# A change to a kernel

A Trainium2 kernel in raw Bass. Each change is traced through the code before it is run; then its result is given, and at the end why.

## The kernel

This version passes the check below. Parts that the changes do not touch are left out, as marked.

~~~python
from contextlib import ExitStack
import concourse.bass as bass
from concourse import mybir
F32 = mybir.dt.float32
F32R = mybir.dt.float32r
U32 = mybir.dt.uint32
ALU = mybir.AluOpType
ACT = mybir.ActivationFunctionType
AX_X = mybir.AxisListType.X
P = 128
BANK = 512
LN_EPS = 1e-5
# ... lines 13 to 16 left out
        self.B, self.N, self.D = x.shape
        self.M, self.C = ctx.shape[1], ctx.shape[2]
        self.TT = self.N // P
        self.T = self.B * self.TT
        self.DC = self.D // P
        self.CC = self.C // P
        self.H = 16
        self.DH0 = self.D // self.H
        self.KT0 = (self.M + self.N) // P
# ... lines 26 to 32 left out
class Norm:
    STEPS = 3
    def __init__(self, nc, tiles, stats, mv, work):
        self.nc, self.tiles, self.stats, self.mv, self.work = nc, tiles, stats, mv, work
    def statistics(self, dve, rows, eps):
# ... lines 38 to 44 left out
        var, guess, half, tmp = (self.work[:, i, 0:n] for i in range(4))
# ... lines 46 to 52 left out
        for _ in range(self.STEPS):
# ... lines 54 to 57 left out
            nc.vector.scalar_tensor_tensor(out=guess, in0=tmp, scalar=1.5, in1=guess, op0=ALU.add, op1=ALU.mult)
            dve.drain()
        self.rstd = guess
    def apply(self, out, row, t):
        return self.nc.vector.tensor_scalar(out, row, self.mv[:, t, 0:1], self.work[:, 1, t:t + 1],
                                            ALU.subtract, ALU.mult)
def layer0(nc, s, g, bank, wide, dram):
    T, H, DH, N, D = s.TT, s.H, s.DH0, s.N, s.D
    ST = 64
    K_SCORE, M_ROW = 3 * DH, 3 * DH
# ... lines 68 to 81 stand in the diff
        b_out = sb("b_out", [P, D])
        b_in = sb("b_in", [P, 1])
        w1 = sb("w1", [P, 8])
        b1 = sb("b1", [P, 8])
        w2 = sb("w2", [P, 8])
        b2 = sb("b2", [P, 1])
        ctx_sb = sb("ctx_sb", [P, T, 2 * D])
        xn = sb("xn", [P, T, D])
# ... lines 90 to 102 stand in the diff
        s_in = sb("s_in", [P, N])
        x_bias = sb("x_bias", [P, T, D])
        stats = sb("stats", [P, T, 6])
        mv = sb("mv", [P, T, 2])
        work = sb("work", [P, 4, T])
        norm = Norm(nc, T, stats, mv, work)
        loaded = sem("l0_weights_loaded")
        filled = sem("l0_constants_filled")
        with nc.Block() as block:
# ... lines 112 to 118 stand in the diff
                                 dram["w_in"].rearrange("(c p) n -> p c n", p=P)).then_inc(loaded, 16)
                    rows = slice(half * s.FM, (half + 1) * s.FM)
                    sp.dma_start(w_out[rows, :], dram["w_out"]).then_inc(loaded, 16)
                    sp.dma_start(b_in[rows, :], dram["b_in"].unsqueeze(1)).then_inc(loaded, 16)
                    for dst, src in ((w1, "w1"), (b1, "b1"), (w2, "w2")):
                        sp.dma_start(dst[rows, :], dram[src][:, 8 * half:8 * half + 8]).then_inc(loaded, 16)
                sp.dma_start(b2[0:s.FM, :], dram["b2"].unsqueeze(1)).then_inc(loaded, 16)
                sp.dma_start(b_out[:], dram["b_out"].partition_broadcast(P)).then_inc(loaded, 16)
                sp.wait_ge(loaded, 16 * 17)
            @block.gpsimd
            def _(pool):
# ... lines 130 to 135 stand in the diff
                nc.gpsimd.memset(k_stack[:, :, :, M_ROW:M_ROW + 1], 1.0)
        with nc.Block() as block:
            @block.vector
            def _(dve):
                nc.vector.tensor_scalar(b_proj[:], b_proj[:], g["gates"][:, 0:1], None, ALU.mult)
                nc.vector.tensor_scalar(b_out[:], b_out[:], g["gates"][:, 1:2], None, ALU.mult)
# ... lines 142 to 151 left out
        dup = sem("l0_dup")
        tr_psum = sem("l0_tr_psum")
        tr_act = sem("l0_tr_act")
        tr_dve = sem("l0_tr_dve")
# ... lines 156 to 168 stand in the diff
        xT2_psum = sem("l0_xT2_psum")
        xT2_act = sem("l0_xT2_act")
        xT2_dve = sem("l0_xT2_dve")
        sin_psum = sem("l0_sin_psum")
        sin_ready = sem("l0_sin_ready")
        unit_ready = sem("l0_unit_ready")
# ... lines 175 to 182 stand in the diff
        def key_source(kt):
            return k_stack[:, kt % 2]
        for b in range(s.B):
            x_b = g["x"][:, b * T:(b + 1) * T, :]
            with nc.Block() as block:
                @block.sync
                def _(sp):
                    sp.dma_start(ctx_sb[:], dram["ctx"][b].rearrange("(t p) n -> p t n", p=P)).then_inc(ctx_ready, 16)
                @block.vector
# ... lines 192 to 201 stand in the diff
                        src = src.rearrange("p (h d) -> p h d", h=H)
                        nc.vector.tensor_copy(dst[:, :, 0:DH].bitcast(F32R), src)
                        dve.drain()
                        return nc.vector.tensor_tensor(dst[:, :, DH:2 * DH], src, dst[:, :, 0:DH], ALU.subtract)
                    def split_queries(src, dst):
                        src = src.rearrange("p (h d) -> p h d", h=H)
                        nc.vector.tensor_copy(dst[:, :, 0:DH].bitcast(F32R), src)
                        dve.drain()
                        return nc.vector.tensor_tensor(dst[:, :, 2 * DH:3 * DH], src, dst[:, :, 0:DH], ALU.subtract)
# ... lines 211 to 214 left out
                    for t in range(NCTX):
                        if t >= 2:
                            dve.wait_ge(tr_psum, b * NI + t - 1)
                        split_keys(ctx_sb[:, t, 0:D], key_source(t)).then_inc(split, 1)
                        if t >= 1:
                            evacuate(t - 1)
                    evacuate(NCTX - 1)
                    dve.wait_ge(xT_psum, 2 * b + 2)
                    nc.vector.tensor_copy(xT[:, 1, :], bank(3)).then_inc(xT_dve, 1)
# ... lines 224 to 237 stand in the diff
                    pool.wait_ge(ctx_ready, 16 * (b + 1))
                    for t in range(NCTX):
                        pool.wait_ge(split, b * (NCTX + T) + t + 1)
                        nc.gpsimd.tensor_copy(key_source(t)[:, :, 2 * DH:3 * DH], key_source(t)[:, :, 0:DH]).then_inc(dup, 1)
                        nc.gpsimd.tensor_copy(v_ones[:, t, :, 0:DH],
                                              ctx_sb[:, t, D:2 * D].rearrange("p (h d) -> p h d", h=H))
                    for t in range(T):
                        pool.wait_ge(split, b * (NCTX + T) + NCTX + t + 1)
                        nc.gpsimd.tensor_copy(q_stack[:, t, :, DH:2 * DH], q_stack[:, t, :, 0:DH])
                        ks = key_source(NCTX + t)
                        pool.drain()
                        nc.gpsimd.tensor_copy(ks[:, :, 2 * DH:3 * DH], ks[:, :, 0:DH]).then_inc(dup, 1)
# ... lines 250 to 259 stand in the diff
                        evacuate(t)
                    act.wait_ge(xT_psum, 2 * b + 1)
                    nc.scalar.activation(xT[:, 0, :], bank(2), ACT.Copy).then_inc(xT_act, 1)
                    for t in range(T):
                        act.wait_ge(v_psum, b * T + t + 1)
                        nc.scalar.activation(v_ones[:, NCTX + t, :, 0:DH],
# ... lines 266 to 284 stand in the diff
                        last.then_inc(tr_psum, 1)
                    for t in range(NCTX):
                        pe.wait_ge(dup, b * (NCTX + T) + t + 1)
                        transposes(t)
                    pe.wait_ge(xn_ready, (b + 1) * T)
                    for c in range(s.DC):
                        for t in range(T):
                            last = nc.tensor.transpose(bank(2 + c)[:, t * P:(t + 1) * P],
                                                       xn[:, t, c * P:(c + 1) * P], g["ident"][:])
# ... lines 294 to 296 left out
                    for t in range(T + 1):
                        if t < T:
                            if t >= 2:
                                pe.wait_ge(split, b * (NCTX + T) + NCTX + t - 1)
                                pe.wait_ge(v_copied, b * T + t - 1)
                            for c in range(s.DC):
                                last = nc.tensor.matmul(bank(2 + 2 * (t % 2))[:, 0:2 * D], xT[:, c, t * P:(t + 1) * P],
                                                        w_qkv[:, c, 0:2 * D], start=(c == 0), stop=(c == s.DC - 1))
                            last.then_inc(qk_psum, 1)
                            for c in range(s.DC):
                                last = nc.tensor.matmul(bank(3 + 2 * (t % 2))[:, 0:D], xT[:, c, t * P:(t + 1) * P],
                                                        w_qkv[:, c, 2 * D:3 * D], start=(c == 0), stop=(c == s.DC - 1))
# ... lines 309 to 420 stand in the diff
                def _(pool):
                    for t in range(T):
                        nc.gpsimd.tensor_tensor(x_bias[:, t, :], x_b[:, t, :], b_proj[:], ALU.add).then_inc(bias_added, 1)
                    for t in range(T):
                        pool.wait_ge(resid, b * T + t + 1)
# ... lines 426 to 435 stand in the diff
                        for t in range(T):
                            last = nc.tensor.transpose(bank(4 + c)[:, t * P:(t + 1) * P],
                                                       xn[:, t, c * P:(c + 1) * P], g["ident"][:])
                        last.then_inc(xT2_psum, 1)
                    pe.wait_ge(xT2_act, b + 1)
                    pe.wait_ge(xT2_dve, b + 1)
                    for c in range(s.DC):
                        last = nc.tensor.matmul(bank(6), w_in[:, c, :], xT[:, c, :], start=(c == 0), stop=(c == s.DC - 1))
                    last.then_inc(sin_psum, 1)
                    pe.wait_ge(unit_used, (b + 1) * 8)
                    for t in range(T):
                        nc.tensor.matmul(bank(t)[:, 0:D], gated[:, t * P:(t + 1) * P], w_out[:],
# ... lines 448 to 453 stand in the diff
                    for i in range(8):
                        if i >= 2:
                            act.wait_ge(unit_used, 8 * b + i - 1)
                        nc.scalar.activation(units[:, i % 2, :], s_in[:], ACT.Relu, bias=b1[:, i:i + 1],
# ... lines 458 to 463 stand in the diff
                        nc.vector.scalar_tensor_tensor(out=x_b[:, t, :], in0=bank(t)[:, 0:D], scalar=g["gates"][:, 0:1],
                                                       in1=x_bias[:, t, :], op0=ALU.mult, op1=ALU.add).then_inc(resid, 1)
                    dve.drain()
                    norm.statistics(dve, lambda t: x_b[:, t, :], LN_EPS)
# ... lines 468 to 473 left out
                    for i in range(8):
# ... lines 475 to 478 left out
                        else:
                            dve.drain()
                            nc.vector.scalar_tensor_tensor(out=gated[:], in0=units[:, i % 2, :], scalar=w2[:, i:i + 1],
                                                           in1=gated[:], op0=ALU.mult, op1=ALU.add).then_inc(unit_used, 1)
                    dve.wait_ge(bias_added, 2 * (b + 1) * T)
                    for t in range(T):
                        dve.wait_ge(ffn_psum, b * T + t + 1)
                        nc.vector.scalar_tensor_tensor(out=x_b[:, t, :], in0=bank(t)[:, 0:D], scalar=g["gates"][:, 1:2],
                                                       in1=x_bias[:, t, :], op0=ALU.mult, op1=ALU.add).then_inc(ffn_done, 1)
def layer1(nc, s, g, bank, dram):
    T, H, DH, N, D = s.TT, s.H, s.DH1, s.N, s.D
    PAIRS = H // 2
    KT = s.KT1
    SCALE = float(DH) ** -0.5
    RING = 8
    UNITS = 2 * (KT + 1)
    MAXES = 2 * T + 1
    with ExitStack() as ctx:
        def sb(name, shape, dt=F32):
            return ctx.enter_context(nc.sbuf_tensor("l1_" + name, shape, dt))
        def sem(name):
            return ctx.enter_context(nc.semaphore(name))
# ... lines 501 to 522 left out
        probs = sb("probs", [P, RING, N])
# ... lines 524 to 526 left out
        denom = sb("denom", [P, N])
        oT = sb("oT", [P, PAIRS, N])
# ... lines 529 to 537 left out
        loaded = sem("l1_weights_loaded")
        with nc.Block() as block:
            @block.sync
            def _(sp):
                sp.dma_start(wq[:], dram["wq"].rearrange("(c p) n -> p c n", p=P)).then_inc(loaded, 16)
                sp.dma_start(wk[:], dram["wkv"][:, 0:s.I1].rearrange("(c p) n -> p c n", p=P)).then_inc(loaded, 16)
                sp.dma_start(wv[:], dram["wkv"][:, s.I1:2 * s.I1].rearrange("(c p) n -> p c n", p=P)).then_inc(loaded, 16)
                sp.dma_start(wo[:], dram["wo"].rearrange("(c p) n -> p c n", p=P)).then_inc(loaded, 16)
                sp.dma_start(null_k[:], dram["null_kv"][0].partition_broadcast(P)).then_inc(loaded, 16)
                sp.dma_start(null_col[0:DH, :], dram["null_kv"][0].unsqueeze(1)).then_inc(loaded, 16)
                sp.dma_start(null_col[DH:2 * DH, :], dram["null_kv"][0].unsqueeze(1)).then_inc(loaded, 16)
                sp.dma_start(null_v[:], dram["null_kv"][1:2, :]).then_inc(loaded, 16)
                sp.dma_start(ln_scale[:], dram["ln_scale"].partition_broadcast(P)).then_inc(loaded, 16)
                sp.dma_start(ln_bias[:], dram["ln_bias"].partition_broadcast(P)).then_inc(loaded, 16)
                sp.wait_ge(loaded, 160)
# ... lines 553 to 592 left out
        negmax = sem("l1_negmax")
        negmaxT = sem("l1_negmaxT")
        max_rows = sem("l1_max_rows")
        s_psum = sem("l1_s_psum")
        exp_done = sem("l1_exp_done")
        pv_done = sem("l1_pv_done")
        summed = sem("l1_summed")
        den_psum = sem("l1_den_psum")
        norm_done = sem("l1_norm_done")
# ... lines 602 to 604 left out
        for b in range(s.B):
            x_b = g["x"][:, b * T:(b + 1) * T, :]
            with nc.Block() as block:
                @block.sync
                def _(sp):
                    sp.dma_start(ctxT[:], dram["ctxT"][b].rearrange("(c p) n -> p c n", p=P)).then_inc(ctx_ready, 16)
                @block.tensor
                def _(pe):
                    pe.wait_ge(ctx_ready, 16 * (b + 1))
                    for n in range(2 * KT):
                        kt, half = divmod(n, 2)
                        if n >= 4:
                            pe.wait_ge(v_act if n % 2 else v_dve, b * KT + (n - 4) // 2 + 1)
# ... lines 618 to 636 left out
                def _(act):
                    for n in range(1, 2 * KT, 2):
                        act.wait_ge(v_psum, 2 * KT * b + n + 1)
                        nc.scalar.activation(v_sb[:, n // 2, BANK:2 * BANK], bank(n % 4), ACT.Copy).then_inc(v_act, 1)
                    act.wait_ge(xT_psum, 2 * b + 1)
                    nc.scalar.activation(xT[:, 0, :], bank(4), ACT.Copy).then_inc(xT_act, 1)
                @block.vector
                def _(dve):
# ... lines 645 to 647 left out
                    for n in range(0, 2 * KT, 2):
                        dve.wait_ge(v_psum, 2 * KT * b + n + 1)
                        nc.vector.tensor_copy(v_sb[:, n // 2, 0:BANK], bank(n % 4)).then_inc(v_dve, 1)
# ... lines 651 to 653 left out
                    nc.vector.tensor_copy(s_null[:], bank(6)[:, 0:T * H].rearrange("p (t h) -> p t h", t=T)).then_inc(null_read, 1)
            with nc.Block() as block:
                @block.tensor
                def _(pe):
# ... lines 658 to 685 left out
                    def transpose_max(p):
                        pe.wait_ge(negmax, b * PAIRS + p + 1)
                        out = max_bank(p, MAXES - 1)
                        for t in range(T):
                            last = nc.tensor.transpose(out[:, t * P:(t + 1) * P], max_cols[:, t, :], g["ident"][:])
                        last.then_inc(negmaxT, 1)
                    def scores(p, u):
                        kt, j = divmod(u, 2)
                        n = p * UNITS + u
                        if n >= 2:
                            pe.wait_ge(exp_done, b * PAIRS * UNITS + n - 1)
                        if u == 0:
                            pe.wait_ge(max_rows, b * PAIRS + p + 1)
                        if kt < KT:
                            first, second = k1[:, p % 2, j, kt * P:(kt + 1) * P], k2[0:DH + 1, p % 2, j, kt * P:(kt + 1) * P]
                        else:
                            first, second = null1[:], null2[0:DH + 1, :]
                        nc.tensor.matmul(bank(n % 2), first, q1[:, p % 2, j, :], start=True, stop=False)
                        nc.tensor.matmul(bank(n % 2), second, q2[0:DH + 1, p % 2, j, :],
                                         start=False, stop=True).then_inc(s_psum, 1)
                    def weigh_values(p, kt):
                        pe.wait_ge(exp_done, b * PAIRS * UNITS + p * UNITS + 2 * kt + 2)
                        if kt == 0 and p >= 1:
                            pe.wait_ge(norm_done, b * PAIRS + p)
                        for j in range(2):
                            h = 2 * p + j
                            if kt < KT:
                                lhsT, rhs = v_sb[:, kt, h * DH:(h + 1) * DH], probs[:, (p * 2 * KT + 2 * kt + j) % RING, :]
                            else:
                                lhsT, rhs = null_v[:], null_p[:, j, :]
                            last = nc.tensor.matmul(bank(4)[j * DH:(j + 1) * DH, :], lhsT, rhs, start=(kt == 0),
                                                    stop=(kt == KT), tile_position=(0, j * DH), skip_group_check=True)
                        last.then_inc(pv_done, 1)
# ... lines 719 to 745 left out
                def _(act):
                    def round_high(p):
                        act.wait_ge(qk_psum, b * PAIRS + p + 1)
                        q, k, i = bank(6), bank(7), p % 2
                        for j in range(2):
                            rows = slice(j * DH, (j + 1) * DH)
# ... lines 752 to 756 left out
                    def place_max(p):
                        act.wait_ge(negmaxT, b * PAIRS + p + 1)
                        src = bank(2 + (p * MAXES + MAXES - 1) % 2)
# ... lines 760 to 765 left out
                    for p in range(PAIRS):
                        for u in range(UNITS):
                            kt, j = divmod(u, 2)
                            n = p * UNITS + u
                            act.wait_ge(s_psum, b * PAIRS * UNITS + n + 1)
                            if kt < KT:
                                m = p * 2 * KT + u
                                if m >= RING:
                                    back_p, back_u = divmod(m - RING, 2 * KT)
                                    act.wait_ge(pv_done, b * PAIRS * (KT + 1) + back_p * (KT + 1) + back_u // 2 + 1)
                                    act.wait_ge(summed, b * PAIRS + back_p + 1)
                                nc.scalar.activation(probs[:, m % RING, :], bank(n % 2), ACT.Exp, scale=SCALE).then_inc(exp_done, 1)
                            else:
                                if p >= 1 and j == 0:
                                    act.wait_ge(pv_done, b * PAIRS * (KT + 1) + p * (KT + 1))
                                    act.wait_ge(summed, b * PAIRS + p)
                                nc.scalar.activation(null_p[:, j, :], bank(n % 2)[0:1, :], ACT.Exp, scale=SCALE).then_inc(exp_done, 1)
# ... lines 783 to 803 left out
                def _(dve):
                    def split_low(p):
                        dve.wait_ge(hi_done, b * PAIRS + p + 1)
                        q, k, i = bank(6), bank(7), p % 2
                        for j in range(2):
                            rows, other = slice(j * DH, (j + 1) * DH), slice((1 - j) * DH, (2 - j) * DH)
# ... lines 810 to 823 left out
                    def normalize(p):
                        dve.wait_ge(den_psum, b * PAIRS + p + 1)
                        nc.vector.reciprocal(denom[:], bank(5))
                        dve.drain()
                        nc.vector.tensor_tensor(oT[:, p, :], bank(4), denom[:], ALU.mult).then_inc(norm_done, 1)
# ... lines 829 to 861 left out
def experts(nc, s, g, bank, dram, out):
    T, D, E, N, B = s.T, s.D, s.E, s.N, s.B
    TB = s.TT
    NB = T // TB
    TOP = 2
# ... lines 867 to 873 left out
    with ExitStack() as ctx:
        def sb(name, shape, dt=F32):
            return ctx.enter_context(nc.sbuf_tensor("moe_" + name, shape, dt))
        def sem(name):
            return ctx.enter_context(nc.semaphore(name))
# ... lines 879 to 885 left out
        zeros = sb("zeros", [P, D])
# ... lines 887 to 891 left out
        before = sb("before", [P, E, E])
# ... lines 893 to 908 left out
        rows = sb("rows", [P, TOP * T, D])
# ... lines 910 to 918 left out
        loaded = sem("moe_router_loaded")
# ... lines 920 to 932 left out
        with nc.Block() as block:
            @block.sync
            def _(sp):
# ... lines 936 to 938 left out
                sp.dma_start(xs_dram.rearrange("(n p) d -> p n d", p=P),
                             zeros[:].unsqueeze(1).to_broadcast([P, TILES * HALVES, D])).then_inc(cleared, 16)
            @block.gpsimd
            def _(pool):
                nc.gpsimd.memset(zeros[:], 0.0).then_inc(zeroed, 1)
# ... lines 944 to 956 left out
            def _(dve):
                for b in range(NB):
# ... lines 959 to 962 left out
                    if b >= 1:
                        dve.wait_ge(xT_psum, 2 * b)
                        nc.vector.tensor_copy(xT[:, 1, (b - 1) * N:b * N], bank(2 * ((b - 1) % 2) + 1)).then_inc(xT_dve, 1)
                dve.wait_ge(xT_psum, 2 * NB)
                nc.vector.tensor_copy(xT[:, 1, (NB - 1) * N:NB * N], bank(2 * ((NB - 1) % 2) + 1)).then_inc(xT_dve, 1)
                dve.wait_ge(lg_psum, 1)
                dve.wait_ge(loaded, 32)
# ... lines 970 to 972 left out
            def _(act):
                for b in range(NB):
                    act.wait_ge(xT_psum, 2 * b + 1)
                    nc.scalar.activation(xT[:, 0, b * N:(b + 1) * N], bank(2 * (b % 2)), ACT.Copy).then_inc(xT_act, 1)
            @block.tensor
            def _(pe):
# ... lines 979 to 988 left out
                pe.wait_ge(loaded, 32)
# ... lines 990 to 996 left out
        with nc.Block() as block:
            @block.vector
            def _(dve):
# ... lines 1000 to 1035 left out
                src, d = 0, 1
                while d <= T:
# ... lines 1038 to 1041 left out
                    src, d = 1 - src, 2 * d
# ... lines 1043 to 1050 left out
                src, d = 0, 1
                while d <= E:
# ... lines 1053 to 1056 left out
                    src, d = 1 - src, 2 * d
# ... lines 1058 to 1075 left out
            def _(act):
                act.wait_ge(tops, 1)
                nc.scalar.activation(top[:, 3, :], top[:, 2, :], ACT.Exp).then_inc(exped, 1)
# ... lines 1079 to 1085 left out
            def _(pool):
                pool.wait_ge(cleared, 16)
                pool.wait_ge(scaled, 1)
                for t in range(T):
                    for k in range(TOP):
                        nc.gpsimd.indirect_dma_start(
                            out=xs_dram, out_offset=bass.IndirectOffsetOnAxis(ap=slot_ids[:, k, t:t + 1], axis=0),
                            in_=rows[:, TOP * t + k, :], in_offset=None).then_inc(scattered, 16)
# ... lines 1094 to 1104 left out
        with nc.Block() as block:
# ... lines 1106 to 1119 left out
                def transposes(i):
                    pe.wait_ge(xs_ready[i % 2], 16 * (i // 2 + 1))
                    if i >= 1:
                        pe.wait_ge(xsT_ready, i)
                    for c in range(s.DC):
                        for h in range(HALVES):
                            last = nc.tensor.transpose(bank(7)[:, c * ROWS + h * P:c * ROWS + (h + 1) * P],
                                                       xs[:, i % 2, h, c * P:(c + 1) * P], g["ident"][:])
                    last.then_inc(xsT_psum, 1)
# ... lines 1129 to 1165 left out
            def _(dve):
                def evacuate_xsT(i):
                    dve.wait_ge(xsT_psum, i + 1)
                    nc.vector.tensor_copy(xsT[:, i % 2], bank(7).rearrange("p (c n) -> p c n", c=s.DC)).then_inc(xsT_ready, 1)
# ... lines 1170 to 1177 left out
                for i in range(TILES):
                    for f in range(FT):
                        k = i * FT + f
                        dve.wait_ge(gate_done, k + 1)
                        nc.vector.tensor_tensor(hid[:, k % 3, :], bank(k % 3)[:, ROWS:2 * ROWS], gate[:, k % 3, :],
                                                ALU.mult).then_inc(hid_ready, 1)
# ... lines 1184 to 1205 left out
        with nc.Block() as block:
# ... lines 1207 to 1214 left out
            def _(dve):
                for t in range(T):
# ... lines 1217 to 1219 left out
                    nc.vector.scalar_tensor_tensor(out=g["x"][:, t, :], in0=rows[:, TOP * t, :], scalar=g["gates"][:, 3:4],
                                                   in1=g["x"][:, t, :], op0=ALU.mult, op1=ALU.add).then_inc(fin, 1)
# ... lines 1222 to 1227 left out
def flamingo(nc, dram, out):
    s = Shapes(dram["x"], dram["ctx"], dram["w_in"], dram["w_router"], dram["moe_w1"], dram["null_kv"], dram["wq"])
    with ExitStack() as ctx:
        def sb(name, shape, dt=F32):
            return ctx.enter_context(nc.sbuf_tensor(name, shape, dt))
        psum = ctx.enter_context(nc.psum_tensor("psum", [P, 8 * BANK], F32))
        def bank(i):
            return psum[:, i * BANK:(i + 1) * BANK]
        def wide(i):
            return psum[:, i * BANK:(i + 2) * BANK]
# ... lines 1238 to 1241 left out
        with nc.Block() as block:
            @block.sync
            def _(sp):
                for i in range(2):
                    for j, name in enumerate(("g_xattn", "g_ffn")):
                        sp.dma_start(gates_raw[:, 2 * i + j:2 * i + j + 1],
                                     dram[name][i:i + 1].partition_broadcast(P)).then_inc(gates_loaded, 16)
                for b in range(s.B):
                    sp.dma_start(g["x"][:, b * s.TT:(b + 1) * s.TT, :],
                                 dram["x"][b].rearrange("(t p) n -> p t n", p=P)).then_inc(x_loaded, 16)
# ... lines 1252 to 1262 left out
        layer0(nc, s, g, bank, wide, dram)
        layer1(nc, s, g, bank, dram)
        experts(nc, s, g, bank, dram, out)
def kernel(**inputs):
    import numpy as np
# ... lines 1268 to 1281 stand in the diff
        "ln_scale": a["L1_xattn_ln_scale"], "ln_bias": a["L1_xattn_ln_bias"],
        "w_router": a["L1_ffn_Wg"], "b_router": a["L1_ffn_bg"],
        "moe_w1": a["L1_ffn_W1"], "moe_w2": a["L1_ffn_W2"], "moe_w3": a["L1_ffn_W3"],
    }
    arrays = {f"in_{k}": np.ascontiguousarray(v) for k, v in arrays.items()}
    nc = bacc.Bacc("TRN2", target_bir_lowering=False, num_devices=1)
    dram = {k[3:]: nc.dram_tensor(k, v.shape, mybir.dt.from_np(v.dtype), kind="ExternalInput").ap()
            for k, v in arrays.items()}
    out = nc.dram_tensor("out_x", a["x"].shape, F32, kind="ExternalOutput").ap()
# ... lines 1291 to 1293 left out
~~~

## The check

Each version is built for the chip and then run in the instruction-level simulator with its race detector on. The run must end, and the outputs must be finite and agree with the reference within bounds. A version can fail by a data race, a semaphore race, a deadlock, NaN or inf, wrong values, a read of memory that it has not written, or a refusal by the build. The simulator fills memory that was never written with NaN and refuses most reads of bytes that still belong to an earlier tile.

## Change 1, to the kernel above

~~~diff
--- before.py
+++ after.py
@@ -68,14 +68,14 @@
     PAIRS, QUADS = H // 2, H // 4
     KT = s.KT0
     SCALE = float(DH) ** -0.5
-    PT_RING = 8
+    PT_RING = 6
     with ExitStack() as ctx:
         def sb(name, shape, dt=F32):
             return ctx.enter_context(nc.sbuf_tensor("l0_" + name, shape, dt))
         def sem(name):
             return ctx.enter_context(nc.semaphore(name))
         w_qkv = sb("w_qkv", [P, s.DC, 3 * D])
-        w_proj = sb("w_proj", [P, QUADS, D])
+        w_proj = sb("w_proj", [P, s.DC, D])
         b_proj = sb("b_proj", [P, D])
         w_in = sb("w_in", [P, s.DC, P])
         w_out = sb("w_out", [P, D])
@@ -90,13 +90,14 @@
         xT = sb("xT", [P, s.DC, N])
         q_stack = sb("q_stack", [P, T, H, ST])
         k_stack = sb("k_stack", [P, 2, H, ST])
-        qT = sb("qT", [P, PAIRS, N], F32R)
         kT = sb("kT", [P, PAIRS, KT * P], F32R)
-        qmT = sb("qmT", [P, 2, 2, N], F32R)
+        qT = sb("qT", [P, 2, 4, N], F32R)
         v_ones = sb("v_ones", [P, KT, H, 2 * DH])
-        probs = sb("probs", [P, PT_RING, 2 * P * 4])
-        oT = sb("oT", [P, QUADS, N])
-        denom = sb("denom", [P, N])
+        probs = sb("probs", [P, PT_RING, 2, N])
+        pv = sb("pv", [P, N])
+        o_tok = sb("o_tok", [P, T, H, DH])
+        recip = sb("recip", [P, T, 4])
+        oT = sb("oT", [P, s.DC, N])
         tile_max = sb("tile_max", [P, T, H, 2])
         units = sb("units", [P, 2, N])
         gated = sb("gated", [P, N])
@@ -112,7 +113,7 @@
             @block.sync
             def _(sp):
                 sp.dma_start(w_qkv[:], dram["w_qkvT"].rearrange("(c p) n -> p c n", p=P)).then_inc(loaded, 16)
-                sp.dma_start(w_proj[:], dram["w_projT"].rearrange("(g p) n -> p g n", p=P)).then_inc(loaded, 16)
+                sp.dma_start(w_proj[:], dram["w_projT"].rearrange("(c p) n -> p c n", p=P)).then_inc(loaded, 16)
                 sp.dma_start(b_proj[:], dram["b_proj"].partition_broadcast(P)).then_inc(loaded, 16)
                 for half in range(2):
                     sp.dma_start(w_in[:, :, half * s.FM:(half + 1) * s.FM],
@@ -130,6 +131,7 @@
                 nc.gpsimd.memset(q_stack[:], 0.0)
                 nc.gpsimd.memset(k_stack[:], 0.0)
                 nc.gpsimd.memset(v_ones[:], 1.0)
+                nc.gpsimd.memset(qT[:].bitcast(F32), 0.0)
                 pool.drain()
                 nc.gpsimd.memset(b2[s.FM:P, :], 0.0)
                 pool.drain()
@@ -156,13 +158,18 @@
         max_psum = sem("l0_max_psum")
         max_read = sem("l0_max_read")
         negmax = sem("l0_negmax")
-        qm_psum = sem("l0_qm_psum")
-        qm_ready = sem("l0_qm_ready")
+        q_psum = sem("l0_q_psum")
+        q_ready = sem("l0_q_ready")
         s_psum = sem("l0_s_psum")
         exp_done = sem("l0_exp_done")
         pv_done = sem("l0_pv_done")
-        norm_done = sem("l0_norm_done")
+        pv_copied = sem("l0_pv_copied")
+        o_psum = sem("l0_o_psum")
+        o_ready = sem("l0_o_ready")
         bias_added = sem("l0_bias_added")
+        oT_psum = sem("l0_oT_psum")
+        oT_act = sem("l0_oT_act")
+        oT_dve = sem("l0_oT_dve")
         proj_psum = sem("l0_proj_psum")
         resid = sem("l0_resid")
         xn2_ready = sem("l0_xn2_ready")
@@ -175,8 +182,7 @@
         unit_used = sem("l0_unit_used")
         ffn_psum = sem("l0_ffn_psum")
         ffn_done = sem("l0_ffn_done")
-        items = [("k", t) for t in range(s.KT0 - T)] + [i for t in range(T) for i in (("k", s.KT0 - T + t), ("q", t))]
-        NI = len(items)
+        NI = s.KT0
         NCTX = s.KT0 - T
         def item_banks(i):
             return (6, 7) if i % 2 == 0 else (0, 1)
@@ -192,10 +198,8 @@
                 def _(dve):
                     n_split = b * (NCTX + 2 * T)
                     def evacuate(i):
-                        kind, t = items[i]
                         dve.wait_ge(tr_psum, b * NI + i + 1)
-                        dst = kT if kind == "k" else qT
-                        nc.vector.tensor_copy(dst[:, 4:8, t * P:(t + 1) * P],
+                        nc.vector.tensor_copy(kT[:, 4:8, i * P:(i + 1) * P],
                                               bank(item_banks(i)[1]).rearrange("p (a n) -> p a n", a=4)
                                               ).then_inc(tr_dve, 1)
                     def split_keys(src, dst):
@@ -224,14 +228,12 @@
                     for t in range(T):
                         dve.wait_ge(qk_psum, b * T + t + 1)
                         kt = NCTX + t
-                        dve.wait_ge(tr_psum, b * NI + (NCTX + 2 * t - 3 if t >= 2 else NCTX - 1 + t))
+                        dve.wait_ge(tr_psum, b * NI + kt - 1)
                         qk = bank(2 + 2 * (t % 2))
                         split_queries(qk[:, 0:D], q_stack[:, t])
                         split_keys(qk[:, D:2 * D], key_source(kt)).then_inc(split, 1)
                         if t >= 1:
-                            evacuate(NCTX + 2 * t - 2)
-                            evacuate(NCTX + 2 * t - 1)
-                    evacuate(NI - 2)
+                            evacuate(kt - 1)
                     evacuate(NI - 1)
                 @block.gpsimd
                 def _(pool):
@@ -250,10 +252,8 @@
                 @block.scalar
                 def _(act):
                     def evacuate(i):
-                        kind, t = items[i]
                         act.wait_ge(tr_psum, b * NI + i + 1)
-                        dst = kT if kind == "k" else qT
-                        nc.scalar.activation(dst[:, 0:4, t * P:(t + 1) * P],
+                        nc.scalar.activation(kT[:, 0:4, i * P:(i + 1) * P],
                                              bank(item_banks(i)[0]).rearrange("p (a n) -> p a n", a=4),
                                              ACT.Copy).then_inc(tr_act, 1)
                     for t in range(NCTX):
@@ -266,19 +266,15 @@
                                              bank(3 + 2 * (t % 2))[:, 0:D].rearrange("p (h d) -> p h d", h=H),
                                              ACT.Copy).then_inc(v_copied, 1)
                         if t >= 1:
-                            evacuate(NCTX + 2 * t - 2)
-                            evacuate(NCTX + 2 * t - 1)
-                    evacuate(NI - 2)
+                            evacuate(NCTX + t - 1)
                     evacuate(NI - 1)
                 @block.tensor
                 def _(pe):
                     def transposes(i):
-                        kind, t = items[i]
                         if i >= 2:
                             pe.wait_ge(tr_act, b * NI + i - 1)
                             pe.wait_ge(tr_dve, b * NI + i - 1)
-                        src = key_source(t) if kind == "k" else q_stack[:, t]
-                        src = src.rearrange("p h r -> p (h r)")
+                        src = key_source(i).rearrange("p h r -> p (h r)")
                         for p in range(PAIRS):
                             dst = bank(item_banks(i)[p // 4])[:, (p % 4) * P:(p % 4 + 1) * P]
                             last = nc.tensor.transpose(dst, src[:, p * P:(p + 1) * P], g["ident"][:])
@@ -309,112 +305,150 @@
                             last.then_inc(v_psum, 1)
                         if t >= 1:
                             pe.wait_ge(dup, b * (NCTX + T) + NCTX + t)
-                            transposes(NCTX + 2 * t - 2)
-                            transposes(NCTX + 2 * t - 1)
-            UNITS = H * KT // 2
+                            transposes(NCTX + t - 1)
+            UNITS = QUADS * KT * 2
             MAXES = H * T * 2
-            STEPS = KT // 2
+            Q_ITEMS = 2 * PAIRS
             with nc.Block() as block:
                 @block.tensor
                 def _(pe):
+                    q_items = [0]
+                    def stack_queries(quad, with_max):
+                        if with_max:
+                            pe.wait_ge(negmax, b * QUADS + quad + 1)
+                        for c in range(2):
+                            if q_items[0] >= 1:
+                                pe.wait_ge(q_ready, b * Q_ITEMS + q_items[0])
+                            p = 2 * quad + c
+                            for t in range(T):
+                                src = q_stack[:, t].rearrange("p h r -> p (h r)")
+                                last = nc.tensor.transpose(bank(7)[:, t * P:(t + 1) * P],
+                                                           src[:, p * P:(p + 1) * P], g["ident"][:])
+                            last.then_inc(q_psum, 1)
+                            q_items[0] += 1
                     def max_scores(n):
                         h, r = divmod(n, 2 * T)
                         t, half = divmod(r, 2)
                         if n >= 2:
                             pe.wait_ge(max_read, b * MAXES + n - 1)
-                        row = (h % 2) * ST
-                        nc.tensor.matmul(bank(4 + n % 2), qT[row:row + K_SCORE, h // 2, t * P:(t + 1) * P],
-                                         kT[row:row + K_SCORE, h // 2, half * BANK:(half + 1) * BANK],
+                        nc.tensor.matmul(bank(4 + n % 2), qT[:, (h // 4) % 2, h % 4, t * P:(t + 1) * P],
+                                         kT[:, h // 2, half * BANK:(half + 1) * BANK],
                                          start=True, stop=True).then_inc(max_psum, 1)
-                    def stack_with_max(quad):
-                        pe.wait_ge(negmax, b * QUADS + quad + 1)
-                        for pair in range(2):
-                            n = b * PAIRS + 2 * quad + pair
-                            if 2 * quad + pair >= 1:
-                                pe.wait_ge(qm_ready, n)
-                            for t in range(T):
-                                src = q_stack[:, t].rearrange("p h r -> p (h r)")
-                                p = 2 * quad + pair
-                                last = nc.tensor.transpose(bank(7)[:, t * P:(t + 1) * P],
-                                                           src[:, p * P:(p + 1) * P], g["ident"][:])
-                            last.then_inc(qm_psum, 1)
                     def scores(n):
-                        quad, r = divmod(n, 4 * STEPS)
-                        step, j = divmod(r, 4)
+                        quad, r = divmod(n, 2 * KT)
+                        kt, c = divmod(r, 2)
                         if n >= 2:
                             pe.wait_ge(exp_done, b * UNITS + n - 1)
-                        pe.wait_ge(qm_ready, b * PAIRS + 2 * quad + j // 2 + 1)
-                        row = (j % 2) * ST
                         for i in range(2):
-                            kt = 2 * step + i
                             last = nc.tensor.matmul(bank(2 * (n % 2) + i),
-                                                    kT[row:row + M_ROW + 1, 2 * quad + j // 2, kt * P:(kt + 1) * P],
-                                                    qmT[row:row + M_ROW + 1, quad % 2, j // 2, :], start=True, stop=True)
+                                                    kT[:, 2 * quad + c, kt * P:(kt + 1) * P],
+                                                    qT[:, quad % 2, 2 * c + i, :], start=True, stop=True)
                         last.then_inc(s_psum, 1)
-                    def weigh_values(group):
-                        quad, step = divmod(group, STEPS)
-                        pe.wait_ge(exp_done, b * UNITS + 4 * group + 4)
-                        if step == 0 and quad >= 1:
-                            pe.wait_ge(norm_done, b * QUADS + quad)
-                        for i in range(2):
-                            kt = 2 * step + i
-                            for j in range(4):
-                                n = 4 * group + j
-                                last = nc.tensor.matmul(bank(6)[32 * j:32 * j + 32, :], v_ones[:, kt, 4 * quad + j, :],
-                                                        probs[:, n % PT_RING, i * BANK:(i + 1) * BANK],
-                                                        start=(kt == 0), stop=(kt == KT - 1), tile_position=(0, 32 * j),
-                                                        skip_group_check=True)
+                    def weigh_values(quad, kt):
+                        n = 2 * (quad * KT + kt)
+                        pe.wait_ge(exp_done, b * UNITS + n + 2)
+                        if kt == 0 and quad >= 1:
+                            pe.wait_ge(pv_copied, b * QUADS + quad)
+                        for j in range(4):
+                            last = nc.tensor.matmul(bank(6)[32 * j:32 * j + 32, :], v_ones[:, kt, 4 * quad + j, :],
+                                                    probs[:, (n + j // 2) % PT_RING, j % 2, :],
+                                                    start=(kt == 0), stop=(kt == KT - 1), tile_position=(0, 32 * j),
+                                                    skip_group_check=True)
                         last.then_inc(pv_done, 1)
+                    def tokens_first(quad):
+                        pe.wait_ge(pv_copied, b * QUADS + quad + 1)
+                        pe.wait_ge(q_ready, b * Q_ITEMS + q_items[0])
+                        for t in range(T):
+                            last = nc.tensor.transpose(bank(7)[:, t * P:(t + 1) * P], pv[:, t * P:(t + 1) * P], g["ident"][:])
+                        last.then_inc(o_psum, 1)
+                    stack_queries(0, False)
+                    pe.wait_ge(q_ready, b * Q_ITEMS + 2)
                     for n in range(8 * T):
                         max_scores(n)
-                    stack_with_max(0)
+                        if n == T:
+                            stack_queries(1, False)
+                    stack_queries(0, True)
                     for quad in range(QUADS):
-                        for step in range(STEPS):
-                            for j in range(4):
-                                u = 4 * step + j
-                                scores(4 * STEPS * quad + u)
+                        pe.wait_ge(q_ready, b * Q_ITEMS + q_items[0])
+                        if quad >= 1:
+                            tokens_first(quad - 1)
+                        for kt in range(KT):
+                            for c in range(2):
+                                u = 2 * kt + c
+                                scores(2 * KT * quad + u)
                                 if quad + 1 < QUADS:
                                     max_scores(8 * T * (quad + 1) + 2 * u)
                                     max_scores(8 * T * (quad + 1) + 2 * u + 1)
-                            if step >= 1:
-                                weigh_values(STEPS * quad + step - 1)
-                        weigh_values(STEPS * quad + STEPS - 1)
+                            if kt >= 1:
+                                weigh_values(quad, kt - 1)
+                        if quad + 2 < QUADS:
+                            if quad >= 1:
+                                pe.wait_ge(o_ready, b * QUADS + quad)
+                            stack_queries(quad + 2, False)
+                        weigh_values(quad, KT - 1)
                         if quad + 1 < QUADS:
-                            stack_with_max(quad + 1)
+                            if quad + 2 >= QUADS:
+                                pe.wait_ge(o_ready, b * QUADS + quad)
+                            stack_queries(quad + 1, True)
+                    tokens_first(QUADS - 1)
                 @block.scalar
                 def _(act):
-                    for n in range(UNITS):
-                        act.wait_ge(s_psum, b * UNITS + n + 1)
-                        if n >= PT_RING:
-                            act.wait_ge(pv_done, b * (UNITS // 4) + n // 4 - 1)
-                        nc.scalar.activation(probs[:, n % PT_RING, :], wide(2 * (n % 2)), ACT.Exp,
-                                             scale=SCALE).then_inc(exp_done, 1)
+                    q_items = [0]
+                    def place_queries(quad):
+                        for c in range(2):
+                            act.wait_ge(q_psum, b * Q_ITEMS + q_items[0] + 1)
+                            for i in range(2):
+                                rows = slice(i * ST, (i + 1) * ST)
+                                last = nc.scalar.activation(qT[rows, quad % 2, 2 * c + i, :], bank(7)[rows, :], ACT.Copy)
+                            last.then_inc(q_ready, 1)
+                            q_items[0] += 1
+                    def copy_values(quad):
+                        act.wait_ge(pv_done, b * QUADS * KT + (quad + 1) * KT)
+                        if quad >= 1:
+                            act.wait_ge(o_psum, b * QUADS + quad)
+                        nc.scalar.activation(pv[:], bank(6), ACT.Copy).then_inc(pv_copied, 1)
+                    place_queries(0)
+                    place_queries(1)
+                    place_queries(0)
+                    for quad in range(QUADS):
+                        for u in range(2 * KT):
+                            n = 2 * KT * quad + u
+                            act.wait_ge(s_psum, b * UNITS + n + 1)
+                            if n >= PT_RING:
+                                act.wait_ge(pv_done, b * QUADS * KT + (n - PT_RING) // 2 + 1)
+                            nc.scalar.activation(probs[:, n % PT_RING], wide(2 * (n % 2)), ACT.Exp,
+                                                 scale=SCALE).then_inc(exp_done, 1)
+                        if quad + 2 < QUADS:
+                            place_queries(quad + 2)
+                        copy_values(quad)
+                        if quad + 1 < QUADS:
+                            place_queries(quad + 1)
                 @block.vector
                 def _(dve):
                     def normalize(quad):
-                        dve.wait_ge(pv_done, b * (UNITS // 4) + STEPS * (quad + 1))
-                        nc.vector.stream_shuffle(denom[:], bank(6), [DH + i % DH for i in range(32)])
+                        dve.wait_ge(o_psum, b * QUADS + quad + 1)
+                        o = bank(7).rearrange("p (t j d) -> p t j d", t=T, j=4)
+                        nc.vector.reciprocal(recip[:], o[:, :, :, DH])
                         dve.drain()
-                        nc.vector.reciprocal(denom[:], denom[:])
-                        dve.drain()
-                        nc.vector.tensor_tensor(oT[:, quad, :], bank(6), denom[:], ALU.mult).then_inc(norm_done, 1)
+                        for t in range(T):
+                            last = nc.vector.tensor_tensor(o_tok[:, t, 4 * quad:4 * quad + 4, :], o[:, t, :, 0:DH],
+                                                           recip[:, t, :].unsqueeze(2).to_broadcast([P, 4, DH]), ALU.mult)
+                        last.then_inc(o_ready, 1)
                     for quad in range(QUADS):
                         for n in range(8 * T * quad, 8 * T * (quad + 1)):
                             h, r = divmod(n, 2 * T)
                             t, half = divmod(r, 2)
                             dve.wait_ge(max_psum, b * MAXES + n + 1)
                             nc.vector.reduce_max(tile_max[:, t, h, half:half + 1], bank(4 + n % 2), AX_X).then_inc(max_read, 1)
+                            if quad >= 2 and n == 8 * T * quad:
+                                normalize(quad - 2)
                         dve.drain()
                         for t in range(T):
                             last = nc.vector.tensor_reduce(
                                 out=q_stack[:, t, 4 * quad:4 * quad + 4, M_ROW:M_ROW + 1].bitcast(F32R),
                                 in_=tile_max[:, t, 4 * quad:4 * quad + 4, :], axis=AX_X, op=ALU.max, negate=True)
                         last.then_inc(negmax, 1)
-                        for pair in range(2):
-                            dve.wait_ge(qm_psum, b * PAIRS + 2 * quad + pair + 1)
-                            nc.vector.tensor_copy(qmT[:, quad % 2, pair, :], bank(7)).then_inc(qm_ready, 1)
-                        if quad >= 1:
-                            normalize(quad - 1)
+                    normalize(QUADS - 2)
                     normalize(QUADS - 1)
             with nc.Block() as block:
                 @block.gpsimd
@@ -426,10 +460,18 @@
                         nc.gpsimd.tensor_tensor(x_bias[:, t, :], x_b[:, t, :], b_out[:], ALU.add).then_inc(bias_added, 1)
                 @block.tensor
                 def _(pe):
-                    for t in range(T):
-                        for q in range(QUADS):
-                            last = nc.tensor.matmul(bank(t)[:, 0:D], oT[:, q, t * P:(t + 1) * P], w_proj[:, q, :],
-                                                    start=(q == 0), stop=(q == QUADS - 1))
+                    for c in range(s.DC):
+                        for t in range(T):
+                            src = o_tok[:, t].rearrange("p h d -> p (h d)")
+                            last = nc.tensor.transpose(bank(4 + c)[:, t * P:(t + 1) * P], src[:, c * P:(c + 1) * P],
+                                                       g["ident"][:])
+                        last.then_inc(oT_psum, 1)
+                    pe.wait_ge(oT_act, b + 1)
+                    pe.wait_ge(oT_dve, b + 1)
+                    for t in range(T):
+                        for c in range(s.DC):
+                            last = nc.tensor.matmul(bank(t)[:, 0:D], oT[:, c, t * P:(t + 1) * P], w_proj[:, c, :],
+                                                    start=(c == 0), stop=(c == s.DC - 1))
                         last.then_inc(proj_psum, 1)
                     pe.wait_ge(xn2_ready, (b + 1) * T)
                     for c in range(s.DC):
@@ -448,6 +490,8 @@
                                          start=True, stop=True).then_inc(ffn_psum, 1)
                 @block.scalar
                 def _(act):
+                    act.wait_ge(oT_psum, 2 * b + 1)
+                    nc.scalar.activation(oT[:, 0, :], bank(4), ACT.Copy).then_inc(oT_act, 1)
                     act.wait_ge(xT2_psum, 2 * b + 1)
                     nc.scalar.activation(xT[:, 0, :], bank(4), ACT.Copy).then_inc(xT2_act, 1)
                     act.wait_ge(sin_ready, b + 1)
@@ -458,6 +502,8 @@
                                              scale=w1[:, i:i + 1]).then_inc(unit_ready, 1)
                 @block.vector
                 def _(dve):
+                    dve.wait_ge(oT_psum, 2 * b + 2)
+                    nc.vector.tensor_copy(oT[:, 1, :], bank(5)).then_inc(oT_dve, 1)
                     for t in range(T):
                         dve.wait_ge(proj_psum, b * T + t + 1)
                         dve.wait_ge(bias_added, 2 * b * T + t + 1)
@@ -1268,14 +1314,10 @@
     import concourse.bacc as bacc
     from concourse.bass_utils import run_bass_kernel_spmd
     a = {k: np.asarray(v) for k, v in inputs.items()}
-    heads, dim = 16, a["x"].shape[2]
-    dh = dim // heads
-    projT = np.zeros((heads, 32, dim), a["L0_xattn_w_proj"].dtype)
-    projT[:, 0:dh, :] = a["L0_xattn_w_proj"].T.reshape(heads, dh, dim)
     arrays = {
         "x": a["x"], "ctx": a["ctx_2048"], "ctxT": a["ctx_2048"].transpose(0, 2, 1),
         "g_xattn": a["g_xattn"], "g_ffn": a["g_ffn"],
-        "w_qkvT": a["L0_xattn_w_qkv"].T, "w_projT": projT.reshape(heads * 32, dim), "b_proj": a["L0_xattn_b_proj"],
+        "w_qkvT": a["L0_xattn_w_qkv"].T, "w_projT": a["L0_xattn_w_proj"].T, "b_proj": a["L0_xattn_b_proj"],
         "w_in": a["L0_ffn_Win"], "b_in": a["L0_ffn_bin_"], "w1": a["L0_ffn_W1"], "b1": a["L0_ffn_b1"],
         "w2": a["L0_ffn_W2"], "b2": a["L0_ffn_b2"], "w_out": a["L0_ffn_Wout"], "b_out": a["L0_ffn_bout"],
         "wq": a["L1_xattn_Wq"], "wkv": a["L1_xattn_Wkv"], "null_kv": a["L1_xattn_null_kv"], "wo": a["L1_xattn_Wout"],
~~~

### Trace

1. Hunks in order.
- `PT_RING` 8→6; `w_proj` becomes [P, DC, D].
- `qmT` and `denom` go; `qT` is now [P,2,4,N]; `probs` is [P,6,2,N]; `pv`, `o_tok`, `recip` are new; `oT` is [P,DC,N].
- The `w_proj` load is rearranged by c; `qT` gets a memset.
- Semaphores `q_psum`, `q_ready`, `pv_copied`, `o_psum`, `o_ready`, `oT_psum`, `oT_act`, `oT_dve` arrive; `qm_*` and `norm_done` go. `NI = s.KT0`.
- Projection block: evacuations and transposes cover keys only, on banks 6/7 and 0/1.
- Attention block: rewritten on banks 0-3 (scores), 4-5 (maxima), 6 (values), 7 (queries and token-major outputs).
- Output block: `o_tok` is transposed through banks 4/5 into `oT`.
- Host: `projT` padding is dropped.

2. Sizes. The maxima cover `half` 0..1 of 512 keys, so KT=8. N=512 gives T=4, and two `oT` evacuations give DC=2, D=256, DH=16, NCTX=4, QUADS=4, PAIRS=8. Per-partition space: `qT` plus `qmT` was 16+8 KiB and is now 16; `probs` goes 32→24; `oT` 8→4; `w_proj` 4→2; `denom` frees 2, `pv` takes 2, `o_tok` takes 4. The total shrinks.

3. Does the key pipeline keep its counts? At t=0, kt=4, DVE waits `tr_psum` ≥ 3: item 2, last reader of `k_stack` slot 0, is done. At t=3, kt=7, it waits for 6, which covers item 5 in slot 1. PE issues `transposes(4)` at t=1 after `dup`, and DVE calls `evacuate(4)` after `split` of t=1. The last `evacuate(NI - 1)` takes item 7. Every item is evacuated once per engine, and banks are guarded by `tr_act`/`tr_dve` ≥ i-1. Queries are transposed only after the block ends.

4. Is the zero-padded query layout right? Head h=4·quad+2c+i sits in q_stack pair 2·quad+c at rows 64i. `place_queries` copies those rows of bank 7 to `qT[rows, quad % 2, 2 * c + i]`; the other 64 rows stay at the memset zero. Scores use `kT[:, 2 * quad + c]`, and maxima use h//2 with h%4. They agree. Partition starts 0 and 64 are the same in source and destination.

5. The maxima now contract all rows, row 48 included. Is that harmful? In batch 0 `q_stack` row 48 is 0 from the memset. In batch 1 it holds batch 0's negated maximum, so the new shift is oldmax − newmax instead of −newmax. It is constant across a query's keys, so softmax cancels it; the size stays about exp(SCALE·oldmax), finite for moderate scores. The input sizes are not printed; overflow would need a scaled maximum near 88. Values should hold.

6. `qT` slots. Item calls are (0,F), (1,F), (0,T), (2,F), (1,T), (3,F), (2,T), (3,T): 16 items, matching `Q_ITEMS`. The (0,T) overwrite follows `negmax` ≥ 1, hence all 32 maxima of quad 0. The (2,F) overwrite of slot 0 runs on ACT after it waited `s_psum` for unit 15, the last quad-0 score. PE re-waits `q_ready` at each quad start (6, 10, 14, 16) before reading. ACT's order `place_queries(quad + 2)`, `copy_values(quad)`, `place_queries(quad + 1)` matches PE's. No cycle here.

7. `probs` ring. Unit 6 waits `pv_done` ≥ 1, group 0 (units 0, 1), the former occupant. `weigh_values(0,0)` is issued after score unit 3, and unit 7's score needs only 6 exps. Unit 15 needs group 4, issued earlier. At n=16 the wait is (10)//2+1=6. It neither underwaits nor locks.

8. Operand shapes. `probs[:, n % PT_RING]` is [128,2,512], while `wide(...)` is [128,1024]. Element counts agree and both are contiguous. Whether the builder demands equal shapes is not shown, and the Trainium skill does not say. This remains a possible refusal, not an established one. In `normalize`, `o` is [P,4,4,32]; `o[:, :, :, DH]` picks the ones column, giving the denominator, and the product reads PSUM with one SBUF operand, which is legal for VectorE.

9. Bank 6. `weigh_values(quad,0)` for quad ≥ 1 waits `pv_copied` ≥ quad, so ACT has read it. `pv` is rewritten only after `o_psum` ≥ quad, meaning the transposes of the previous quad have completed. Both hazards are covered.

10. Bank 7 has three users: PE writes, ACT reads queries, DVE reads outputs in `normalize`. ACT's reads are covered by `q_ready`. For DVE, list the sequence:
- Quad 1: `tokens_first(0)`, DVE `normalize(0)` after the first quad-2 maximum, then PE waits `o_ready` ≥ 1 before `stack_queries(3, False)`.
- Quad 2: `tokens_first(1)`, `normalize(1)`, then PE waits `o_ready` ≥ 2 before `stack_queries(3, True)`.
- Quad 3: `tokens_first(2)` raises `o_psum` to 3. DVE runs `normalize(QUADS - 2)`, reading bank 7. PE runs 16 scores and the weighing, and both `if quad + 2 < QUADS` and `if quad + 1 < QUADS` are false, so no `o_ready` wait is executed. Then `tokens_first(QUADS - 1)` writes bank 7.

11. Is that last write ordered after `normalize(2)` some other way? Its waits are `pv_copied` ≥ 4 and `q_ready` ≥ 16. `pv_copied` comes from ACT's `copy_values(3)`, which waited `pv_done` and `o_psum` ≥ 3, both raised by PE. `q_ready` 16 came from `place_queries(3)`, before quad 3. The last DVE signals PE consumed are `negmax` 4 and `max_read`, both issued before `normalize(2)`. `o_ready` 3 has no waiter anywhere. So DVE's `reciprocal` and four `tensor_tensor` reads of bank 7 are unordered with PE's transposes into the same bank and quadrants. The Trainium skill's PSUM page calls TensorE writing against a VectorE read of one bank × quadrant a collision that hardware neither arbitrates nor stalls. In typical timing DVE finishes long before, so values would look right; but nothing enforces it.

12. Output block. PE writes banks 4/5 from `o_tok` after the block edge, waits `oT_act` and `oT_dve` ≥ b+1, then reuses banks 4/5 only after that and `xn2_ready`. `w_proj` is [256 rows by c], matching `w_projT` unpadded and `o_tok` order h·16+d. Correct.

13. Weighing. The missing `o_ready` wait before the final `tokens_first` is present on every batch and schedule as an absent ordering; the shape mismatch in step 8 is only possible, and the row-48 shift appears harmless. The forecast is a data race on PSUM bank 7 between `tokens_first(QUADS - 1)` and `normalize(QUADS - 2)`.

Verdict before the run: it fails with a data race (chance of passing: 13 in 100).

### Result

The version failed with a data race.

~~~text
PsumBankConflict: PSUM bank conflict (core 0): PE WRITE(psum) and the earlier DVE READ(psum) both use PSUM bank 7, partitions 0-31, and nothing orders them: the earlier instruction is DVE instruction #219 and engine PE is only synchronized with DVE instructions through #214.
Prior Instruction I-1718 : DVE TensorTensor out=[dt.float32@l0_o_tok_set+896:[[1024, 128], [1, 64]]] in=[dt.float32@psum_set+3968:[[4096, 128], [32, 4], [1, 16]], dt.float32@l0_recip_set+12:[[16, 128], [1, 4], [0, 16]]] op=AluOpType.mult  update:S[l0_o_ready]++1
Current Instruction I-1169 :  PE Matmult wait:S[l0_q_ready]>=16 out=[dt.float32@psum_set+3584:[[4096, 128], [1, 128]]] in=[dt.float32@ident_set:[[128, 128], [1, 128]], dt.float32@l0_pv_set:[[512, 128], [1, 128]]] start_tensor_calc=True stop_tensor_calc=True is_transpose=True tile_size=(128, 128) tile_position=(0, 0) 
~~~

## Trying a fix

Step 11 found it. The write waiting on l0_q_ready >= 16 is tokens_first(QUADS - 1); DVE #219, reading psum offset 3968 and writing o_tok offset 896, is the last multiply of normalize(2). PE, synchronized through #214, needs o_ready at QUADS - 1.

~~~diff
--- before.py
+++ after.py
@@ -391,4 +391,5 @@
                                 pe.wait_ge(o_ready, b * QUADS + quad)
                             stack_queries(quad + 1, True)
+                    pe.wait_ge(o_ready, b * QUADS + QUADS - 1)
                     tokens_first(QUADS - 1)
                 @block.scalar
~~~

The third o_ready increment of a batch follows every bank 7 read of normalize(2), so the final transposes now come after them. No cycle forms: normalize(2) needs o_psum 3, raised at the start of quad 3. The fourth increment depends on transposes after the wait. Remaining risks are the output block and the next batch, where stale row 48 shifts the maxima; both look sound on recount. Chance of passing: 88 in 100.

The patched version passed the check.

The run confirms that the added wait removes the reported conflict and that no second failure follows it in the simulator; the patched version was not run on a chip. The patch cures the fault. It gives up only the freedom of the last transposes to overlap `normalize(QUADS - 2)`. Moving the `quad + 2 >= QUADS` wait out from under `if quad + 1 < QUADS` would give the same wait on the last trip; that form was not run.

## Why change 1 failed

The deciding rule is in the message and the PSUM page of the Trainium skill: two engines on one bank and quadrant must be ordered, since the hardware neither arbitrates nor stalls.

Before the change, PE filled bank 7 in the attention block only in `stack_with_max`, and `pe.wait_ge(qm_ready, n)` held each refill within a batch until DVE had copied the last one out. `normalize` read bank 6, whose first write for the next quad waited for `norm_done`.

On a chip, 32 score and 32 value matmuls lie between `o_psum` 3 and this write, against five short DVE operations, so a collision is unlikely but not excluded by any wait (not run).

The trace in hindsight. The forecast was right. Steps 10 and 11 decided it, by listing the users of bank 7 quad by quad. The first result settles step 8's doubt: the build accepted the shapes of `probs[:, n % PT_RING]` and `wide(...)`, because the simulator reached the last `tokens_first`, which needs all those activations. That run stopped in batch 0, so it did not test step 5's stale row 48. The patched version leaves that row as it is and passes, so the values hold for the check's inputs; input sizes that are not printed still bound the claim, and so does the printed code, which does not show how many batches there are. Step 11's "In typical timing DVE finishes long before" is an estimate no run shows.

To carry over. When a pipelined loop's cross-engine waits sit inside guards such as `quad + 1 < QUADS`, trace the last trip and the call after the loop, and check that each reuse of a PSUM bank and quadrant is still ordered, by a wait or a chain of waits, after the last access of every other engine.
